# A change to a kernel

A Trainium2 kernel in raw Bass. Each change is traced through the code before it is run; then its result is given, and at the end why.

## The inputs

The reference program's inputs, by name, type and shape:

~~~text
x: float32 [128, 128, 384]
adj: bool [128, 128, 128]
L0_gnn_W: float32 [12, 384, 32]
L0_gnn_b: float32 [32]
L0_gnn_w_src: float32 [12, 32, 1]
L0_gnn_w_dst: float32 [12, 32, 1]
L0_gnn_H_w: float32 [384, 384]
L0_gnn_H_b: float32 [384]
L1_gnn_Wq: float32 [384, 384]
L1_gnn_bq: float32 [384]
L1_gnn_Wk: float32 [384, 384]
L1_gnn_bk: float32 [384]
L1_gnn_Wv: float32 [384, 384]
L1_gnn_bv: float32 [384]
L1_gnn_Wf: float32 [384, 384]
L1_gnn_bf: float32 [384]
~~~

## The kernel

This version passes the check below. Parts that the changes do not touch are left out, as marked.

~~~python
from contextlib import ExitStack
import concourse.bass as bass
from concourse import mybir
ALU = mybir.AluOpType
ACT = mybir.ActivationFunctionType
AX_X = mybir.AxisListType.X
F32 = mybir.dt.float32
BF16 = mybir.dt.bfloat16
F16 = mybir.dt.float16
I32 = mybir.dt.int32
RMAX = bass.bass_isa.ReduceOp.max
U8 = mybir.dt.uint8
P = 128
UNROLL = 4
EPS = 1e-5
MASKED0 = -999.0
NEG = -9e15
SLOPE = 0.2
PS = 1024.0
HS = 1024.0
W_TOP, V_TOP = 2.0 ** 13, 2.0 ** 5
W_H, W_G, W_Q, W_K, W_V, W_F, V0, V1, M_GB = range(9)
def program(nc, x, adj, W, b, w_src, w_dst, HwT, H_b, Wq, bq, Wk, bk, Wv, bv, Wf, bf, out):
    NB, N, D = x.shape
    E = b.shape[0]
    A = D // E
    HEADS = 6
    DH = D // HEADS
    KC = D // P
    HP = P // DH
    AB = 512 // N
    assert N == P and KC == 3 and A == 12 and E == 32 and HP == 2 and NB % UNROLL == 0
    SCALE = float(DH) ** -0.5
    with ExitStack() as ctx:
        def sb(name, shape, dt=F32):
            return ctx.enter_context(nc.sbuf_tensor(name, shape, dt))
        def sem(name):
            return ctx.enter_context(nc.semaphore(name))
# ... lines 39 to 46 left out
        fac = sb("fac", [P, 8])
        qkb = sb("qkb", [P, 2, KC])
        bvr = sb("bvr", [P, D])
        bfr = sb("bfr", [P, D])
        b0r = sb("b0r", [P, E])
# ... lines 52 to 54 left out
        sel_b = sb("sel_b", [96, P], BF16)
        hb = sb("hb", [96, D])
        hbp = sb("hbp", [96, D], BF16)
# ... lines 58 to 60 left out
        xin = sb("xin", [P, 4, D])
# ... lines 62 to 66 left out
        sg = sb("sg", [P, 2, D])
        hq = sb("hq", [P, 2, D])
        c0 = sb("c0", [P, 2, D])
        h0T = sb("h0T", [P, 2, 2, KC, N], F16)
        th = sb("th", [P, 2, D])
        ths = sb("ths", [P, 2, D])
        hp32 = sb("hp32", [P, 2, A, E])
        hp = sb("hp", [P, 2, 2, A, E + 1], F16)
        sd32 = sb("sd32", [P, 2 * A])
        sdn = sb("sdn", [P, 2, 3, 32], BF16)
        sdp = sb("sdp", [96, 2, N], BF16)
        u2 = sb("u2", [P, 2, A, N])
        lk = sb("lk", [P, 2, A, N])
        p0 = sb("p0", [P, 2, A, N])
        p0T = sb("p0T", [P, 2, 2, A, N], F16)
        mx0 = sb("mx0", [P, 2, A])
        rd0 = sb("rd0", [P, 2, A])
        feat = sb("feat", [P, 2, D])
        fneg = sb("fneg", [P, 2, D])
        fexp = sb("fexp", [P, 2, D])
        fg = sb("fg", [P, 2, D])
        eg = sb("eg", [P, 2, D])
        x1 = sb("x1", [P, 2, D])
        x1b = sb("x1b", [P, 2, D])
        h1 = sb("h1", [P, 2, D])
        h1T = sb("h1T", [P, 2, 2, KC, N], F16)
        qkT = sb("qkT", [P, 2, 2, KC, N])
        vp32 = sb("vp32", [P, 2, HEADS, DH])
        vp = sb("vp", [P, 2, 2, HEADS, DH + 1], F16)
        p1 = sb("p1", [P, 2, HP, KC, N])
        p1T = sb("p1T", [P, 2, 2, HP, KC, N], F16)
        mx1 = sb("mx1", [P, 2, HP, KC])
        mxn = sb("mxn", [P, 2, HP, KC])
        rd1 = sb("rd1", [P, 2, HEADS])
        cx = sb("cx", [P, 2, D])
        cxT = sb("cxT", [P, 2, 2, KC, N], F16)
        res = sb("res", [P, 2, D])
        bst = [sb(f"bst{i}", [P, 2, 6]) for i in range(2)]
        mv = [sb(f"mv{i}", [P, 2, 2]) for i in range(2)]
        ve = [sb(f"ve{i}", [P, 2, 1]) for i in range(2)]
        rstd = [sb(f"rstd{i}", [P, 2, 1]) for i in range(2)]
        nmr = [sb(f"nmr{i}", [P, 2, 1]) for i in range(2)]
        ps = ctx.enter_context(nc.psum_tensor("ps", [P, 8, 512], F32))
        def bank(i, n=N, k=KC):
            return ps[:, i, 0:k * n].rearrange("p (c n) -> p c n", n=n)
        B_H0T, B_GATE, B_H, B_SD, B_CTXT, B_OUT, B_PV1, B_PV0, B_H1T, B_V = 4, 4, 6, 3, 2, 0, 5, 5, 3, 7
        B_P1T, B_QK, B_P0T, B_SC = 0, 1, 4, 0
        Z_BANKS = (2, 3, 7)
        def w32(m):
            return (u2, p0, lk)[m // 2][:, m % 2, 0:KC * D // N, :].rearrange("p a n -> p (a n)").rearrange(
                "p (c n) -> p c n", n=D)
# ... lines 118 to 127 left out
        scales_done = sem("scales_done")
        weights_done = sem("weights_done")
        x_loaded = [sem(f"x_loaded{i}") for i in range(4)]
        adj_loaded = [sem(f"adj_loaded{i}") for i in range(4)]
        stored = [sem(f"stored{i}") for i in range(2)]
        names = """bn0_done aggr0_done ve0_done rstd0_done nmr0_done h0_done xh_done mask_done
            h0T_mm h0T_done H_mm th_done hp_done gate_mm tg_done ths_done sd32_done sdhi_done sdr1_done
            sdmid_done sdlo_done sdT_mm sd_done h0Th_done h1Th_done cxTh_done z_mm u2a_done u2_done lka_done lk_done mx0a_done mx0_done p0a_done p0_done
            p0Ta_mm p0T_mm p0Tah_done p0Th_done p0Ta_done p0T_done p1Th_done hph_done hpl_done vh_done vl_done pv0_mm rd0_done feat_done fneg_done fexp_done fg_done fc_done eg_done x1_done sg_done hq_done hg_done c0_done
            bn1_done aggr1_done ve1_done rstd1_done nmr1_done h1_done x1b_done h1T_mm h1T_done qk_mm qk_done
            v_mm v_done sc_mm mx1_done mxn_done p1_done p1T_mm p1T_done pv1_mm rd1_done cx_done cxT_mm cxT_done
            out_mm res_done""".split()
        s = {n: sem(n) for n in names}
        def after(eng, name, g):
            if not isinstance(g, int) or 0 <= g < NB:
                eng.wait_ge(s[name], g + 1)
        def steps(eng, body):
            def fixed(t):
                body(t, t % UNROLL, t // UNROLL, lambda k: 0 <= t - k < NB)
            for t in range(-1, 2 * UNROLL):
                fixed(t)
            with eng.Fori(2, NB // UNROLL - 1) as turn:
                for j in range(UNROLL):
                    body(turn * UNROLL + j, j, turn, lambda k: True)
            for t in range(NB - UNROLL, NB + 3):
                fixed(t)
        block = ctx.enter_context(nc.Block())
        @block.sync
        def _(sp):
            def load(g, slot):
                sp.dma_start(xin[:, slot, :], x[g]).then_inc(x_loaded[slot], 16)
                sp.dma_start(adj8[:, slot, :], adj[g]).then_inc(adj_loaded[slot], 16)
            def on_rows(v, rows):
                return v.rearrange("(o n) -> o n", o=1).to_broadcast([rows, v.shape[0]])
            load(0, 0)
            for n, (dst, src) in enumerate([
                    (w32(W_H), W), (w32(W_G), HwT), (w32(W_Q), Wq), (w32(W_K), Wk), (w32(W_V), Wv), (w32(W_F), Wf), (hb[:], on_rows(H_b, 96)), (b0r[:], on_rows(b, P)), (bvr[:], on_rows(bv, P)),
                    (w_ds[:, 0, :], on_rows(w_dst, P)), (w_ds[:, 1, :], on_rows(w_src, P)),
                    (qkb[:, 0, :], bq), (qkb[:, 1, :], bk), (bfr[:], on_rows(bf, P))]):
                sp.dma_start(dst, src).then_inc(w_loaded[n], 16)
            load(1, 1)
            def body(t, j, turn, live):
                if live(-2):
                    after(sp, "xh_done", t - 2)
                    after(sp, "mask_done", t - 2)
                    load(t + 2, (j + 2) % 4)
                if live(3):
                    after(sp, "res_done", t - 3)
                    sp.dma_start(out[t - 3], res[:, (j - 3) % 2, :]).then_inc(stored[(j - 3) % 2], 16)
            steps(sp, lambda t, j, turn, live: None if isinstance(t, int) and t < 0 else body(t, j, turn, live))
            for i in range(2):
                sp.wait_ge(stored[i], 16 * (NB // 2))
        @block.gpsimd
        def _(pool):
# ... lines 182 to 193 left out
            for r in range(3):
                for m, first in ((sel_d, 0), (one_s, A)):
# ... lines 196 to 198 left out
                    count += 1
                    pool.wait_ge(setup_pool, count)
                nc.gpsimd.affine_select(out=sel_b[:], in_=sel_b[:], compare_op=ALU.not_equal, fill=1.0,
                                        base=-32 * r, pattern=[[0, P]], channel_multiplier=1).then_inc(setup_pool, 1)
                count += 1
                pool.wait_ge(setup_pool, count)
            nc.gpsimd.memset(sdn[:], 0.0).then_inc(setup_pool, 1)
            pool.wait_ge(maxima_done, 1)
            nc.gpsimd.partition_all_reduce(wall[:], wmax[:], P, RMAX).then_inc(maxima_spread, 1)
            for n in (9, 10, 13):
                pool.wait_ge(w_loaded[n], 16)
            def body(t, j, turn, live):
                if live(1):
                    after(pool, "tg_done", t - 1)
                if live(0):
                    after(pool, "h0_done", t)
                    nc.gpsimd.tensor_tensor(xh[:, j % 2, :], xin[:, j, :], h0[:, j, :], ALU.add).then_inc(s["xh_done"], 1)
                if live(1):
                    g, i, k = t - 1, (j - 1) % 2, (j - 1) % 4
                    nc.gpsimd.tensor_scalar(sg[:, i, :], tg[:, i, :], 1.0, 0.5, ALU.add, ALU.mult).then_inc(s["sg_done"], 1)
                    nc.gpsimd.tensor_scalar(hq[:, i, :], h0[:, k, :], 1.0, 1.0, ALU.add, ALU.mult).then_inc(s["hq_done"], 1)
                    after(pool, "sg_done", g)
                    after(pool, "hq_done", g)
                    nc.gpsimd.tensor_tensor(hq[:, i, :], hq[:, i, :], sg[:, i, :], ALU.mult).then_inc(s["hg_done"], 1)
                    after(pool, "hg_done", g)
                    nc.gpsimd.tensor_tensor(c0[:, i, :], xh[:, i, :], hq[:, i, :], ALU.subtract).then_inc(s["c0_done"], 1)
                if live(2):
                    g, i = t - 2, (j - 2) % 2
                    after(pool, "ve1_done", g)
                    nc.gpsimd.tensor_tensor(rstd[1][:, i, :], ve[1][:, i, :], mhalf[:], ALU.pow).then_inc(s["rstd1_done"], 1)
                if live(0):
                    after(pool, "th_done", t)
                    after(pool, "sd32_done", t - 1)
                    nc.gpsimd.tensor_tensor(ths[:], th[:, j % 2, :].unsqueeze(1).to_broadcast([P, 2, D]), w_ds[:],
                                            ALU.mult).then_inc(s["ths_done"], 1)
                if live(-1):
                    g, i, k = t + 1, (j + 1) % 2, (j + 1) % 4
                    pool.wait_ge(adj_loaded[k], 16 * (turn + (1 if j == 3 else 0)) + 16)
                    after(pool, "sc_mm", g - 4)
                    after(pool, "ve0_done", g)
                    nc.gpsimd.tensor_tensor(rstd[0][:, i, :], ve[0][:, i, :], mhalf[:], ALU.pow).then_inc(s["rstd0_done"], 1)
                    nc.gpsimd.tensor_scalar(maskb[:, k, :], adj8[:, k, :], -1.0, -NEG, ALU.add,
                                            ALU.mult).then_inc(s["mask_done"], 1)
                if live(2):
                    g, i = t - 2, (j - 2) % 2
                    after(pool, "x1_done", g)
                    after(pool, "res_done", g - 2)
                    nc.gpsimd.tensor_tensor(x1b[:, i, :], x1[:, i, :], bfr[:], ALU.add).then_inc(s["x1b_done"], 1)
                if live(0):
                    after(pool, "hph_done", t)
                    nc.gpsimd.tensor_tensor(hp[:, j % 2, 1, :, 0:E], hp32[:, j % 2], hp[:, j % 2, 0, :, 0:E],
                                            ALU.subtract).then_inc(s["hpl_done"], 1)
                if live(2):
                    after(pool, "vh_done", t - 2)
                    nc.gpsimd.tensor_tensor(vp[:, j % 2, 1, :, 0:DH], vp32[:, j % 2], vp[:, j % 2, 0, :, 0:DH],
                                            ALU.subtract).then_inc(s["vl_done"], 1)
            steps(pool, body)
        @block.scalar
        def _(act):
            act.wait_ge(scales_done, 1)
            act.wait_ge(weights_done, 1)
            def body(t, j, turn, live):
                a, b_, c, d = t, t - 1, t - 2, t - 3
                i0, i1 = j % 2, (j + 1) % 2
                if live(2):
                    after(act, "fneg_done", c)
                    nc.scalar.activation(fexp[:, i0, :], fneg[:, i0, :], ACT.Exp).then_inc(s["fexp_done"], 1)
                if live(1):
                    after(act, "z_mm", b_)
                    after(act, "lk_done", b_ - 2)
                    after(act, "lka_done", b_ - 2)
                    nc.scalar.mul(u2[:, i1, 2 * AB:A, :], bank(Z_BANKS[2], k=AB), SLOPE).then_inc(s["u2_done"], 1)
                    nc.scalar.mul(u2[:, i1, 0:2 * AB, :],
                                  ps[:, Z_BANKS[0]:Z_BANKS[0] + 2, :].rearrange("p b (c n) -> p (b c) n", n=N),
                                  SLOPE).then_inc(s["u2a_done"], 1)
                if live(3):
                    after(act, "p1T_mm", d)
                    nc.scalar.mul(p1T[:, i1, 0], p1T_banks, PS).then_inc(s["p1Th_done"], 1)
                if live(0):
                    after(act, "H_mm", a)
                    after(act, "ths_done", a - 2)
                    nc.scalar.activation(th[:, i0, :], ps[:, B_H, 0:D], ACT.Tanh,
                                         scale=inv[:, W_H:W_H + 1]).then_inc(s["th_done"], 1)
                if live(2):
                    after(act, "nmr1_done", c)
                    after(act, "h1T_mm", c - 2)
                    nc.scalar.activation(h1[:, i0, :], x1[:, i0, :], ACT.Relu, bias=nmr[1][:, i0, :],
                                         scale=rstd[1][:, i0, :]).then_inc(s["h1_done"], 1)
                if live(0):
                    after(act, "gate_mm", a)
                    after(act, "sg_done", a - 2)
                    nc.scalar.activation(tg[:, i0, :], ps[:, B_GATE, 0:D], ACT.Tanh,
                                         scale=fac[:, W_G:W_G + 1]).then_inc(s["tg_done"], 1)
                if live(0):
                    after(act, "hp_done", a)
                    nc.scalar.copy(hp[:, i0, 0, :, 0:E], hp32[:, i0]).then_inc(s["hph_done"], 1)
                if live(2):
                    after(act, "h1T_mm", c)
                    nc.scalar.mul(h1T[:, i0, 0], bank(B_H1T), HS).then_inc(s["h1Th_done"], 1)
                if live(3):
                    after(act, "cxT_mm", d)
                    nc.scalar.copy(cxT[:, i1, 0], bank(B_CTXT)).then_inc(s["cxTh_done"], 1)
                if live(1):
                    after(act, "p0T_mm", b_ - 2)
                    for part, heads in heads_of.items():
                        after(act, f"mx0{part}_done", b_)
                        for h in range(heads.start, heads.stop):
                            last = nc.scalar.activation(p0[:, i1, h, :], lk[:, i1, h, :], ACT.Exp, bias=mx0[:, i1, h:h + 1])
                        last.then_inc(s[f"p0{part}_done"], 1)
                if live(-1):
                    after(act, "nmr0_done", t + 1)
                    after(act, "hq_done", t - 3)
                    after(act, "xh_done", t - 3)
                    nc.scalar.activation(h0[:, (j + 1) % 4, :], xin[:, (j + 1) % 4, :], ACT.Relu,
                                         bias=nmr[0][:, i1, :], scale=rstd[0][:, i1, :]).then_inc(s["h0_done"], 1)
                if live(0):
                    after(act, "sdT_mm", a)
                    after(act, "z_mm", a - 2)
                    nc.scalar.copy(sdp[:, i0, :], sdT_bank).then_inc(s["sd_done"], 1)
                if live(2):
                    after(act, "v_done", c)
                    nc.scalar.copy(vp[:, i0, 0, :, 0:DH], vp32[:, i0]).then_inc(s["vh_done"], 1)
                if live(1):
                    for part, heads in heads_of.items():
                        after(act, f"p0T{part}_mm", b_)
                        nc.scalar.mul(p0T[:, i1, 0, heads, :], p0T_banks[part], PS).then_inc(s[f"p0T{part}h_done"], 1)
                if live(2):
                    after(act, "mxn_done", c)
# ... lines 327 to 332 left out
                if live(-1):
                    after(act, "h0T_mm", t + 1)
                    nc.scalar.mul(h0T[:, i1, 0], bank(B_H0T), HS).then_inc(s["h0Th_done"], 1)
            steps(act, body)
        @block.vector
        def _(dve):
            count = 0
            def chain(instruction):
                nonlocal count
                count += 1
                instruction.then_inc(setup_dve, 1)
                dve.wait_ge(setup_dve, count)
# ... lines 345 to 383 left out
            def norm(k, src, g, i, between):
                nc.vector.bn_stats(bst[k][:, i, :], src).then_inc(s[f"bn{k}_done"], 1)
                after(dve, f"bn{k}_done", g)
                between()
                nc.vector.bn_aggr(mv[k][:, i, :], bst[k][:, i, :]).then_inc(s[f"aggr{k}_done"], 1)
                after(dve, f"aggr{k}_done", g)
                nc.vector.tensor_scalar(ve[k][:, i, :], mv[k][:, i, 1:2], EPS, None, ALU.add).then_inc(s[f"ve{k}_done"], 1)
            def norm_bias(k, g, i):
                after(dve, f"rstd{k}_done", g)
                nc.vector.scalar_tensor_tensor(nmr[k][:, i, :], mv[k][:, i, 0:1], -1.0, rstd[k][:, i, :],
                                               ALU.mult, ALU.mult).then_inc(s[f"nmr{k}_done"], 1)
            def low_part(name, low, source, scale, high, g):
                after(dve, f"{name}h_done", g)
                nc.vector.scalar_tensor_tensor(low, source, scale, high, ALU.mult,
                                               ALU.subtract).then_inc(s[f"{name}_done"], 1)
            pv1 = ps[:, B_PV1, 0:HEADS * (DH + 1)].rearrange("p (h e) -> p h e", e=DH + 1)
            def body(t, j, turn, live):
                a, b_, c, d = t, t - 1, t - 2, t - 3
                i0, i1 = j % 2, (j + 1) % 2
                if live(2):
                    pv = ps[:, B_PV0, 0:A * (E + 1)].rearrange("p (a e) -> p a e", e=E + 1)
                    after(dve, "pv0_mm", c)
                    nc.vector.reciprocal(rd0[:, i0, :], pv[:, :, E:E + 1]).then_inc(s["rd0_done"], 1)
                    after(dve, "rd0_done", c)
                    nc.vector.scalar_tensor_tensor(feat[:, i0, :].rearrange("p (a e) -> p a e", e=E), pv[:, :, 0:E],
                                                   inv[:, V0:V0 + 1], rd0[:, i0, :].unsqueeze(2).to_broadcast([P, A, E]),
                                                   ALU.mult, ALU.mult).then_inc(s["feat_done"], 1)
                    after(dve, "feat_done", c)
                    nc.vector.tensor_scalar(fneg[:, i0, :], feat[:, i0, :], 0.0, None, ALU.min).then_inc(s["fneg_done"], 1)
                if live(0):
                    low_part("h0T", h0T[:, i0, 1], bank(B_H0T), HS, h0T[:, i0, 0], a)
                if live(2):
                    after(dve, "c0_done", c)
                    nc.vector.scalar_tensor_tensor(fg[:, i0, :], feat[:, i0, :], 0.0, sg[:, i0, :], ALU.max,
                                                   ALU.mult).then_inc(s["fg_done"], 1)
                    after(dve, "fg_done", c)
                    nc.vector.tensor_tensor(fg[:, i0, :], fg[:, i0, :], c0[:, i0, :], ALU.add).then_inc(s["fc_done"], 1)
                    after(dve, "fexp_done", c)
                    nc.vector.tensor_tensor(eg[:, i0, :], fexp[:, i0, :], sg[:, i0, :], ALU.mult).then_inc(s["eg_done"], 1)
                    after(dve, "eg_done", c)
                    after(dve, "fc_done", c)
                    after(dve, "x1b_done", c - 2)
                    after(dve, "h1_done", c - 2)
                    nc.vector.tensor_tensor(x1[:, i0, :], eg[:, i0, :], fg[:, i0, :], ALU.add).then_inc(s["x1_done"], 1)
                def leaky_last():
                    if live(1):
                        after(dve, "u2_done", b_)
                        after(dve, "p0_done", b_ - 2)
                        nc.vector.scalar_tensor_tensor(lk[:, i1, 2 * AB:A, :], bank(Z_BANKS[2], k=AB), MASKED0,
                                                       u2[:, i1, 2 * AB:A, :], ALU.max, ALU.max).then_inc(s["lk_done"], 1)
                if live(2):
                    after(dve, "x1_done", c)
# ... lines 436 to 440 left out
                if live(1):
                    after(dve, "u2a_done", b_)
                    after(dve, "p0_done", b_ - 2)
                    nc.vector.scalar_tensor_tensor(
                        lk[:, i1, 0:2 * AB, :],
                        ps[:, Z_BANKS[0]:Z_BANKS[0] + 2, :].rearrange("p b (c n) -> p (b c) n", n=N), MASKED0,
                        u2[:, i1, 0:2 * AB, :], ALU.max, ALU.max).then_inc(s["lka_done"], 1)
                if live(2):
                    norm_bias(1, c, i0)
                def values():
                    if live(0):
                        after(dve, "th_done", a)
                        nc.vector.scalar_tensor_tensor(hp32[:, i0], ps[:, B_H, 0:D].rearrange("p (a e) -> p a e", e=E),
                                                       fac[:, W_H:W_H + 1], b0r[:].unsqueeze(1).to_broadcast([P, A, E]),
                                                       ALU.mult, ALU.add).then_inc(s["hp_done"], 1)
                if live(-1):
                    k = (j + 1) % 4
                    dve.wait_ge(x_loaded[k], 16 * (turn + (1 if j == 3 else 0)) + 16)
                    norm(0, xin[:, k, :], t + 1, i1, values)
                else:
                    values()
                if live(3):
                    after(dve, "pv1_mm", d)
                    nc.vector.reciprocal(rd1[:, i1, :], pv1[:, :, DH:DH + 1]).then_inc(s["rd1_done"], 1)
                    after(dve, "rd1_done", d)
                    nc.vector.tensor_tensor(cx[:, i1, :].rearrange("p (h e) -> p h e", e=DH), pv1[:, :, 0:DH],
                                            rd1[:, i1, :].unsqueeze(2).to_broadcast([P, HEADS, DH]),
                                            ALU.mult).then_inc(s["cx_done"], 1)
                if live(1):
                    after(dve, "lka_done", b_)
                    nc.vector.tensor_reduce(mx0[:, i1, 0:2 * AB], lk[:, i1, 0:2 * AB, :], AX_X, ALU.max,
                                            negate=True).then_inc(s["mx0a_done"], 1)
                if live(2):
                    low_part("h1T", h1T[:, i0, 1], bank(B_H1T), HS, h1T[:, i0, 0], c)
                if live(3):
                    low_part("cxT", cxT[:, i1, 1], bank(B_CTXT), 1.0, cxT[:, i1, 0], d)
                if live(1):
                    after(dve, "lk_done", b_)
                    nc.vector.tensor_reduce(mx0[:, i1, 2 * AB:A], lk[:, i1, 2 * AB:A, :], AX_X, ALU.max,
                                            negate=True).then_inc(s["mx0_done"], 1)
                if live(-1):
                    norm_bias(0, t + 1, i1)
                if live(0):
                    hi, mid, lo = (sdn[:, i0, r, 0:2 * A] for r in range(3))
                    after(dve, "ths_done", a)
                    nc.vector.tensor_reduce(sd32[:], ths[:].rearrange("p k (a e) -> p (k a) e", e=E), AX_X,
                                            ALU.add).then_inc(s["sd32_done"], 1)
                    after(dve, "sd32_done", a)
                    after(dve, "sdT_mm", a - 2)
# ... lines 490 to 493 left out
                    nc.vector.tensor_copy(mid, sd32[:]).then_inc(s["sdmid_done"], 1)
                    after(dve, "sdmid_done", a)
                    nc.vector.tensor_tensor(lo, sd32[:], mid, ALU.subtract).then_inc(s["sdlo_done"], 1)
                if live(2):
                    after(dve, "v_mm", c)
                    nc.vector.scalar_tensor_tensor(vp32[:, i0], ps[:, B_V, 0:D].rearrange("p (h e) -> p h e", e=DH),
                                                   fac[:, W_V:W_V + 1], bvr[:].rearrange("p (h e) -> p h e", e=DH),
                                                   ALU.mult, ALU.add).then_inc(s["v_done"], 1)
                if live(3):
                    after(dve, "out_mm", d)
                    after(dve, "x1b_done", d)
                    if not isinstance(d, int) or d >= 2:
                        dve.wait_ge(stored[i1], 32 * turn + 16 * ((j - 3) // 2))
                    nc.vector.scalar_tensor_tensor(res[:, i1, :], ps[:, B_OUT, 0:D], fac[:, W_F:W_F + 1], x1b[:, i1, :],
                                                   ALU.mult, ALU.add).then_inc(s["res_done"], 1)
                if live(2):
                    after(dve, "qk_mm", c)
                    nc.vector.scalar_tensor_tensor(qkT[:, i0, :, :, :],
                                                   ps[:, B_QK:B_QK + 2, 0:KC * N].rearrange("p b (c n) -> p b c n", n=N),
                                                   inv[:, W_Q:W_Q + 1], qkb[:].unsqueeze(3).to_broadcast([P, 2, KC, N]),
                                                   ALU.mult, ALU.add).then_inc(s["qk_done"], 1)
                if live(2):
                    scores = ps[:, B_SC:B_SC + 2, 0:KC * N].rearrange("p b (c n) -> p b c n", n=N)
                    after(dve, "sc_mm", c)
                    nc.vector.tensor_reduce(mx1[:, i0, :, :], scores, AX_X, ALU.max).then_inc(s["mx1_done"], 1)
                    after(dve, "mx1_done", c)
                    nc.vector.tensor_scalar(mxn[:, i0, :, :], mx1[:, i0, :, :], -SCALE, None, ALU.mult).then_inc(s["mxn_done"], 1)
                if live(1):
                    for part, heads in heads_of.items():
# ... lines 523 to 525 left out
        def _(pe):
# ... lines 527 to 529 left out
            def transposes(dst, src):
                for c in range(KC):
                    last = nc.tensor.transpose(dst[:, c, :], src[:, c * P:(c + 1) * P], ident[:])
                return last
            def values_of(dst, pT, v):
                mm(dst, pT[:, 0, :], v[:, 0, :], start=True, stop=False)
                mm(dst, pT[:, 0, :], v[:, 1, :], start=False, stop=False)
                return mm(dst, pT[:, 1, :], v[:, 0, :], start=False, stop=True)
            def project(dst, name, xT, w, g, start=True):
                after(pe, f"{name}h_done", g)
                for c in range(KC):
                    for n, part in enumerate((whi, wlo)):
                        mm(dst, xT[:, 0, c, :], part[:, w, c, :], start=(start and c == 0 and n == 0), stop=False)
                after(pe, f"{name}_done", g)
                for c in range(KC):
                    last = mm(dst, xT[:, 1, c, :], whi[:, w, c, :], start=False, stop=(c == KC - 1))
                return last
            def body(t, j, turn, live):
# ... lines 548 to 553 left out
                    last.then_inc(s["p1T_mm"], 1)
                if live(0):
                    project(ps[:, B_H, 0:D], "h0T", h0T[:, i0], W_H, a).then_inc(s["H_mm"], 1)
                if live(3):
                    after(pe, "p1T_done", d)
                    after(pe, "vl_done", d)
                    after(pe, "feat_done", c)
                    for h in range(HEADS):
                        last = values_of(ps[:, B_PV1, h * (DH + 1):(h + 1) * (DH + 1)],
                                         p1T[:, i1, :, h % 2, h // 2, :], vp[:, i1, :, h, :])
                    last.then_inc(s["pv1_mm"], 1)
                if live(0):
                    mm(ps[:, B_GATE, 0:D], sel_b[:], hbp[:], start=True, stop=False)
                    project(ps[:, B_GATE, 0:D], "h0T", h0T[:, i0], W_G, a, start=False).then_inc(s["gate_mm"], 1)
                if live(2):
                    after(pe, "h1_done", c)
                    after(pe, "lka_done", t - 1)
                    transposes(bank(B_H1T), h1[:, i0, :]).then_inc(s["h1T_mm"], 1)
                if live(3):
                    after(pe, "cx_done", d)
                    after(pe, "lka_done", t - 1)
                    transposes(bank(B_CTXT), cx[:, i1, :]).then_inc(s["cxT_mm"], 1)
                if live(2):
                    after(pe, "lk_done", t - 1)
                    project(ps[:, B_V, 0:D], "h1T", h1T[:, i0], W_V, c).then_inc(s["v_mm"], 1)
                if live(3):
                    project(ps[:, B_OUT, 0:D], "cxT", cxT[:, i1], W_F, d).then_inc(s["out_mm"], 1)
                if live(2):
                    for n, w in enumerate((W_Q, W_K)):
                        for m in range(KC):
# ... lines 584 to 586 left out
                                          h1T[:, i0, x, k, :], start=(n_ == 0),
                                          stop=(n_ == 3 * KC - 1))
                    last.then_inc(s["qk_mm"], 1)
                if live(0):
                    after(pe, "sdlo_done", a)
                    nc.tensor.transpose(sdT_bank, sdn[:, i0].rearrange("p r m -> p (r m)"), identb[:]).then_inc(s["sdT_mm"], 1)
                if live(1):
                    after(pe, "p0a_done", b_)
                    after(pe, "tg_done", a)
                    after(pe, "hp_done", a)
                    for h in range(A):
                        if h == 2 * AB:
                            after(pe, "p0_done", b_)
                        last = nc.tensor.transpose(bank(B_P0T + h // AB, k=AB)[:, h % AB, :], p0[:, i1, h, :], ident[:])
                        if h == 2 * AB - 1:
                            last.then_inc(s["p0Ta_mm"], 1)
                    last.then_inc(s["p0T_mm"], 1)
                if live(2):
                    after(pe, "res_done", t - 3)
                    after(pe, "qk_done", c)
                    mk = maskb[:, (j - 2) % 4, :].unsqueeze(1).to_broadcast([P, KC, N])
                    for n in range(HP):
# ... lines 609 to 614 left out
                if live(0):
                    after(pe, "sd_done", a)
                    after(pe, "mask_done", a)
                    after(pe, "v_done", t - 2)
                    mk = maskb[:, j, :].unsqueeze(1).to_broadcast([P, AB, N])
                    for n, z in enumerate(Z_BANKS):
                        zb = bank(z, k=AB)
# ... lines 622 to 626 left out
                if live(1):
                    after(pe, "p0Ta_done", b_)
                    after(pe, "hpl_done", b_)
                    for h in range(A):
                        if h == 2 * AB:
                            after(pe, "p0T_done", b_)
                        last = values_of(ps[:, B_PV0, h * (E + 1):(h + 1) * (E + 1)],
                                         p0T[:, i1, :, h, :], hp[:, i1, :, h, :])
                    last.then_inc(s["pv0_mm"], 1)
                if live(-1):
                    after(pe, "h0_done", t + 1)
# ... lines 638 to 641 left out
def kernel(x, adj, L0_gnn_W, L0_gnn_b, L0_gnn_w_src, L0_gnn_w_dst, L0_gnn_H_w, L0_gnn_H_b, L1_gnn_Wq, L1_gnn_bq,
# ... lines 643 to 647 left out
    def rows(w):
        return np.ascontiguousarray(np.asarray(w).reshape(3, 128, -1).transpose(1, 0, 2))
    def cols(v):
        return np.ascontiguousarray(np.asarray(v).reshape(3, 128).T)
    W = np.asarray(L0_gnn_W)
# ... lines 653 to 663 left out
    for name, v in arrays.items():
        drams[name] = nc.dram_tensor(f"in_{name}", v.shape, mb.dt.from_np(v.dtype), kind="ExternalInput").ap()
    shape = arrays["x"].shape
    out = nc.dram_tensor("out_x", shape, mb.dt.float32, kind="ExternalOutput").ap()
# ... lines 668 to 671 left out
~~~

## The check

Each version is built for the chip and then run in the instruction-level simulator with its race detector on. The run must end, and the outputs must be finite and agree with the reference within bounds. A version can fail by a data race, a semaphore race, a deadlock, NaN or inf, wrong values, a read of memory that it has not written, or a refusal by the build. The simulator fills memory that was never written with NaN and refuses most reads of bytes that still belong to an earlier tile. The race detector takes semaphore waits and drains, with what follows from them, as order. Queue order serves between TensorE's matmuls and transposes, except in the row-tile case below; on another engine it does not order a compute instruction's write after an earlier compute instruction's read, whatever the distance. It also counts as data races, when nothing orders them, two engines on one PSUM bank and 32-partition quadrant, reads included; two matmuls from different row tiles of one tiling mode into one bank and quadrant; and two Pool instructions in which different Q7 cores both read or both write the same 16 partitions, the cores being counted from each operand's start partition. A wait on an engine's compute instruction covers its earlier compute instructions. Most reads of SBUF or PSUM bytes last written under another tensor's name are refused, padding included.

## Change 1, to the kernel above

~~~diff
--- before.py
+++ after.py
@@ -70,6 +70,7 @@
         h0T = sb("h0T", [P, 2, 2, KC, N], F16)
         th = sb("th", [P, 2, D])
         ths = sb("ths", [P, 2, D])
+        hs = sb("hs", [P, 2, A, E])
         hp32 = sb("hp32", [P, 2, A, E])
         hp = sb("hp", [P, 2, 2, A, E + 1], F16)
         sd32 = sb("sd32", [P, 2 * A])
@@ -82,16 +83,16 @@
         mx0 = sb("mx0", [P, 2, A])
         rd0 = sb("rd0", [P, 2, A])
         feat = sb("feat", [P, 2, D])
-        fneg = sb("fneg", [P, 2, D])
+        fpos = sb("fpos", [P, 2, D])
         fexp = sb("fexp", [P, 2, D])
-        fg = sb("fg", [P, 2, D])
         eg = sb("eg", [P, 2, D])
         x1 = sb("x1", [P, 2, D])
         x1b = sb("x1b", [P, 2, D])
         h1 = sb("h1", [P, 2, D])
         h1T = sb("h1T", [P, 2, 2, KC, N], F16)
         qkT = sb("qkT", [P, 2, 2, KC, N])
-        vp32 = sb("vp32", [P, 2, HEADS, DH])
+        vs = sb("vs", [P, 2, D])
+        vp32 = sb("vp32", [P, 2, D])
         vp = sb("vp", [P, 2, 2, HEADS, DH + 1], F16)
         p1 = sb("p1", [P, 2, HP, KC, N])
         p1T = sb("p1T", [P, 2, 2, HP, KC, N], F16)
@@ -100,6 +101,7 @@
         rd1 = sb("rd1", [P, 2, HEADS])
         cx = sb("cx", [P, 2, D])
         cxT = sb("cxT", [P, 2, 2, KC, N], F16)
+        outs = sb("outs", [P, 2, D])
         res = sb("res", [P, 2, D])
         bst = [sb(f"bst{i}", [P, 2, 6]) for i in range(2)]
         mv = [sb(f"mv{i}", [P, 2, 2]) for i in range(2)]
@@ -109,7 +111,7 @@
         ps = ctx.enter_context(nc.psum_tensor("ps", [P, 8, 512], F32))
         def bank(i, n=N, k=KC):
             return ps[:, i, 0:k * n].rearrange("p (c n) -> p c n", n=n)
-        B_H0T, B_GATE, B_H, B_SD, B_CTXT, B_OUT, B_PV1, B_PV0, B_H1T, B_V = 4, 4, 6, 3, 2, 0, 5, 5, 3, 7
+        B_H0T, B_GATE, B_H, B_SD, B_CTXT, B_OUT, B_PV1, B_PV0, B_H1T, B_V = 4, 4, 6, 3, 4, 0, 5, 5, 3, 7
         B_P1T, B_QK, B_P0T, B_SC = 0, 1, 4, 0
         Z_BANKS = (2, 3, 7)
         def w32(m):
@@ -133,10 +135,10 @@
         names = """bn0_done aggr0_done ve0_done rstd0_done nmr0_done h0_done xh_done mask_done
             h0T_mm h0T_done H_mm th_done hp_done gate_mm tg_done ths_done sd32_done sdhi_done sdr1_done
             sdmid_done sdlo_done sdT_mm sd_done h0Th_done h1Th_done cxTh_done z_mm u2a_done u2_done lka_done lk_done mx0a_done mx0_done p0a_done p0_done
-            p0Ta_mm p0T_mm p0Tah_done p0Th_done p0Ta_done p0T_done p1Th_done hph_done hpl_done vh_done vl_done pv0_mm rd0_done feat_done fneg_done fexp_done fg_done fc_done eg_done x1_done sg_done hq_done hg_done c0_done
+            p0Ta_mm p0T_mm p0Tah_done p0Th_done p0Ta_done p0T_done p1Th_done hph_done hpl_done vh_done vl_done pv0_mm rd0_done feat_done fpos_done fexp_done elu_done eg_done x1_done sg_done hq_done hg_done c0_done
             bn1_done aggr1_done ve1_done rstd1_done nmr1_done h1_done x1b_done h1T_mm h1T_done qk_mm qk_done
             v_mm v_done sc_mm mx1_done mxn_done p1_done p1T_mm p1T_done pv1_mm rd1_done cx_done cxT_mm cxT_done
-            out_mm res_done""".split()
+            out_mm hs_done vs_done outs_done res_done""".split()
         s = {n: sem(n) for n in names}
         def after(eng, name, g):
             if not isinstance(g, int) or 0 <= g < NB:
@@ -207,6 +209,7 @@
             nc.gpsimd.partition_all_reduce(wall[:], wmax[:], P, RMAX).then_inc(maxima_spread, 1)
             for n in (9, 10, 13):
                 pool.wait_ge(w_loaded[n], 16)
+            pool.wait_ge(scales_done, 1)
             def body(t, j, turn, live):
                 if live(1):
                     after(pool, "tg_done", t - 1)
@@ -231,6 +234,10 @@
                     after(pool, "sd32_done", t - 1)
                     nc.gpsimd.tensor_tensor(ths[:], th[:, j % 2, :].unsqueeze(1).to_broadcast([P, 2, D]), w_ds[:],
                                             ALU.mult).then_inc(s["ths_done"], 1)
+                if live(0):
+                    after(pool, "hs_done", t)
+                    nc.gpsimd.tensor_tensor(hp32[:, j % 2], hs[:, j % 2], b0r[:].unsqueeze(1).to_broadcast([P, A, E]),
+                                            ALU.add).then_inc(s["hp_done"], 1)
                 if live(-1):
                     g, i, k = t + 1, (j + 1) % 2, (j + 1) % 4
                     pool.wait_ge(adj_loaded[k], 16 * (turn + (1 if j == 3 else 0)) + 16)
@@ -249,9 +256,20 @@
                     nc.gpsimd.tensor_tensor(hp[:, j % 2, 1, :, 0:E], hp32[:, j % 2], hp[:, j % 2, 0, :, 0:E],
                                             ALU.subtract).then_inc(s["hpl_done"], 1)
                 if live(2):
+                    after(pool, "vs_done", t - 2)
+                    nc.gpsimd.tensor_tensor(vp32[:, j % 2, :], vs[:, j % 2, :], bvr[:], ALU.add).then_inc(s["v_done"], 1)
+                if live(2):
                     after(pool, "vh_done", t - 2)
-                    nc.gpsimd.tensor_tensor(vp[:, j % 2, 1, :, 0:DH], vp32[:, j % 2], vp[:, j % 2, 0, :, 0:DH],
+                    nc.gpsimd.tensor_tensor(vp[:, j % 2, 1, :, 0:DH], vp32[:, j % 2, :].rearrange("p (h e) -> p h e", e=DH),
+                                            vp[:, j % 2, 0, :, 0:DH],
                                             ALU.subtract).then_inc(s["vl_done"], 1)
+                if live(3):
+                    after(pool, "x1b_done", t - 3)
+                    after(pool, "outs_done", t - 3)
+                    if not isinstance(t, int) or t - 3 >= 2:
+                        pool.wait_ge(stored[(j - 3) % 2], 32 * turn + 16 * ((j - 3) // 2))
+                    nc.gpsimd.tensor_tensor(res[:, (j - 3) % 2, :], outs[:, (j - 3) % 2, :], x1b[:, (j - 3) % 2, :],
+                                            ALU.add).then_inc(s["res_done"], 1)
             steps(pool, body)
         @block.scalar
         def _(act):
@@ -261,8 +279,8 @@
                 a, b_, c, d = t, t - 1, t - 2, t - 3
                 i0, i1 = j % 2, (j + 1) % 2
                 if live(2):
-                    after(act, "fneg_done", c)
-                    nc.scalar.activation(fexp[:, i0, :], fneg[:, i0, :], ACT.Exp).then_inc(s["fexp_done"], 1)
+                    after(act, "feat_done", c)
+                    nc.scalar.activation(fexp[:, i0, :], feat[:, i0, :], ACT.Exp).then_inc(s["fexp_done"], 1)
                 if live(1):
                     after(act, "z_mm", b_)
                     after(act, "lk_done", b_ - 2)
@@ -279,6 +297,9 @@
                     after(act, "ths_done", a - 2)
                     nc.scalar.activation(th[:, i0, :], ps[:, B_H, 0:D], ACT.Tanh,
                                          scale=inv[:, W_H:W_H + 1]).then_inc(s["th_done"], 1)
+                if live(0):
+                    nc.scalar.activation(hs[:, i0], ps[:, B_H, 0:D].rearrange("p (a e) -> p a e", e=E), ACT.Identity,
+                                         scale=fac[:, W_H:W_H + 1]).then_inc(s["hs_done"], 1)
                 if live(2):
                     after(act, "nmr1_done", c)
                     after(act, "h1T_mm", c - 2)
@@ -289,12 +310,12 @@
                     after(act, "sg_done", a - 2)
                     nc.scalar.activation(tg[:, i0, :], ps[:, B_GATE, 0:D], ACT.Tanh,
                                          scale=fac[:, W_G:W_G + 1]).then_inc(s["tg_done"], 1)
+                if live(2):
+                    after(act, "h1T_mm", c)
+                    nc.scalar.mul(h1T[:, i0, 0], bank(B_H1T), HS).then_inc(s["h1Th_done"], 1)
                 if live(0):
                     after(act, "hp_done", a)
                     nc.scalar.copy(hp[:, i0, 0, :, 0:E], hp32[:, i0]).then_inc(s["hph_done"], 1)
-                if live(2):
-                    after(act, "h1T_mm", c)
-                    nc.scalar.mul(h1T[:, i0, 0], bank(B_H1T), HS).then_inc(s["h1Th_done"], 1)
                 if live(3):
                     after(act, "cxT_mm", d)
                     nc.scalar.copy(cxT[:, i1, 0], bank(B_CTXT)).then_inc(s["cxTh_done"], 1)
@@ -305,6 +326,10 @@
                         for h in range(heads.start, heads.stop):
                             last = nc.scalar.activation(p0[:, i1, h, :], lk[:, i1, h, :], ACT.Exp, bias=mx0[:, i1, h:h + 1])
                         last.then_inc(s[f"p0{part}_done"], 1)
+                if live(2):
+                    after(act, "v_mm", c)
+                    nc.scalar.activation(vs[:, i0, :], ps[:, B_V, 0:D], ACT.Identity,
+                                         scale=fac[:, W_V:W_V + 1]).then_inc(s["vs_done"], 1)
                 if live(-1):
                     after(act, "nmr0_done", t + 1)
                     after(act, "hq_done", t - 3)
@@ -315,9 +340,13 @@
                     after(act, "sdT_mm", a)
                     after(act, "z_mm", a - 2)
                     nc.scalar.copy(sdp[:, i0, :], sdT_bank).then_inc(s["sd_done"], 1)
+                if live(3):
+                    after(act, "out_mm", d)
+                    nc.scalar.activation(outs[:, i1, :], ps[:, B_OUT, 0:D], ACT.Identity,
+                                         scale=fac[:, W_F:W_F + 1]).then_inc(s["outs_done"], 1)
                 if live(2):
                     after(act, "v_done", c)
-                    nc.scalar.copy(vp[:, i0, 0, :, 0:DH], vp32[:, i0]).then_inc(s["vh_done"], 1)
+                    nc.scalar.copy(vp[:, i0, 0, :, 0:DH], vp32[:, i0, :].rearrange("p (h e) -> p h e", e=DH)).then_inc(s["vh_done"], 1)
                 if live(1):
                     for part, heads in heads_of.items():
                         after(act, f"p0T{part}_mm", b_)
@@ -409,22 +438,21 @@
                                                    inv[:, V0:V0 + 1], rd0[:, i0, :].unsqueeze(2).to_broadcast([P, A, E]),
                                                    ALU.mult, ALU.mult).then_inc(s["feat_done"], 1)
                     after(dve, "feat_done", c)
-                    nc.vector.tensor_scalar(fneg[:, i0, :], feat[:, i0, :], 0.0, None, ALU.min).then_inc(s["fneg_done"], 1)
+                    nc.vector.tensor_scalar(fpos[:, i0, :], feat[:, i0, :], 0.0, None, ALU.max).then_inc(s["fpos_done"], 1)
                 if live(0):
                     low_part("h0T", h0T[:, i0, 1], bank(B_H0T), HS, h0T[:, i0, 0], a)
                 if live(2):
+                    after(dve, "fpos_done", c)
+                    after(dve, "fexp_done", c)
+                    nc.vector.scalar_tensor_tensor(eg[:, i0, :], fexp[:, i0, :], 1.0, fpos[:, i0, :], ALU.min,
+                                                   ALU.add).then_inc(s["elu_done"], 1)
+                    after(dve, "elu_done", c)
                     after(dve, "c0_done", c)
-                    nc.vector.scalar_tensor_tensor(fg[:, i0, :], feat[:, i0, :], 0.0, sg[:, i0, :], ALU.max,
-                                                   ALU.mult).then_inc(s["fg_done"], 1)
-                    after(dve, "fg_done", c)
-                    nc.vector.tensor_tensor(fg[:, i0, :], fg[:, i0, :], c0[:, i0, :], ALU.add).then_inc(s["fc_done"], 1)
-                    after(dve, "fexp_done", c)
-                    nc.vector.tensor_tensor(eg[:, i0, :], fexp[:, i0, :], sg[:, i0, :], ALU.mult).then_inc(s["eg_done"], 1)
+                    nc.vector.tensor_tensor(eg[:, i0, :], eg[:, i0, :], sg[:, i0, :], ALU.mult).then_inc(s["eg_done"], 1)
                     after(dve, "eg_done", c)
-                    after(dve, "fc_done", c)
                     after(dve, "x1b_done", c - 2)
                     after(dve, "h1_done", c - 2)
-                    nc.vector.tensor_tensor(x1[:, i0, :], eg[:, i0, :], fg[:, i0, :], ALU.add).then_inc(s["x1_done"], 1)
+                    nc.vector.tensor_tensor(x1[:, i0, :], eg[:, i0, :], c0[:, i0, :], ALU.add).then_inc(s["x1_done"], 1)
                 def leaky_last():
                     if live(1):
                         after(dve, "u2_done", b_)
@@ -447,18 +475,6 @@
                         u2[:, i1, 0:2 * AB, :], ALU.max, ALU.max).then_inc(s["lka_done"], 1)
                 if live(2):
                     norm_bias(1, c, i0)
-                def values():
-                    if live(0):
-                        after(dve, "th_done", a)
-                        nc.vector.scalar_tensor_tensor(hp32[:, i0], ps[:, B_H, 0:D].rearrange("p (a e) -> p a e", e=E),
-                                                       fac[:, W_H:W_H + 1], b0r[:].unsqueeze(1).to_broadcast([P, A, E]),
-                                                       ALU.mult, ALU.add).then_inc(s["hp_done"], 1)
-                if live(-1):
-                    k = (j + 1) % 4
-                    dve.wait_ge(x_loaded[k], 16 * (turn + (1 if j == 3 else 0)) + 16)
-                    norm(0, xin[:, k, :], t + 1, i1, values)
-                else:
-                    values()
                 if live(3):
                     after(dve, "pv1_mm", d)
                     nc.vector.reciprocal(rd1[:, i1, :], pv1[:, :, DH:DH + 1]).then_inc(s["rd1_done"], 1)
@@ -474,10 +490,17 @@
                     low_part("h1T", h1T[:, i0, 1], bank(B_H1T), HS, h1T[:, i0, 0], c)
                 if live(3):
                     low_part("cxT", cxT[:, i1, 1], bank(B_CTXT), 1.0, cxT[:, i1, 0], d)
-                if live(1):
-                    after(dve, "lk_done", b_)
-                    nc.vector.tensor_reduce(mx0[:, i1, 2 * AB:A], lk[:, i1, 2 * AB:A, :], AX_X, ALU.max,
-                                            negate=True).then_inc(s["mx0_done"], 1)
+                def maximum_last():
+                    if live(1):
+                        after(dve, "lk_done", b_)
+                        nc.vector.tensor_reduce(mx0[:, i1, 2 * AB:A], lk[:, i1, 2 * AB:A, :], AX_X, ALU.max,
+                                                negate=True).then_inc(s["mx0_done"], 1)
+                if live(-1):
+                    k = (j + 1) % 4
+                    dve.wait_ge(x_loaded[k], 16 * (turn + (1 if j == 3 else 0)) + 16)
+                    norm(0, xin[:, k, :], t + 1, i1, maximum_last)
+                else:
+                    maximum_last()
                 if live(-1):
                     norm_bias(0, t + 1, i1)
                 if live(0):
@@ -494,18 +517,6 @@
                     nc.vector.tensor_copy(mid, sd32[:]).then_inc(s["sdmid_done"], 1)
                     after(dve, "sdmid_done", a)
                     nc.vector.tensor_tensor(lo, sd32[:], mid, ALU.subtract).then_inc(s["sdlo_done"], 1)
-                if live(2):
-                    after(dve, "v_mm", c)
-                    nc.vector.scalar_tensor_tensor(vp32[:, i0], ps[:, B_V, 0:D].rearrange("p (h e) -> p h e", e=DH),
-                                                   fac[:, W_V:W_V + 1], bvr[:].rearrange("p (h e) -> p h e", e=DH),
-                                                   ALU.mult, ALU.add).then_inc(s["v_done"], 1)
-                if live(3):
-                    after(dve, "out_mm", d)
-                    after(dve, "x1b_done", d)
-                    if not isinstance(d, int) or d >= 2:
-                        dve.wait_ge(stored[i1], 32 * turn + 16 * ((j - 3) // 2))
-                    nc.vector.scalar_tensor_tensor(res[:, i1, :], ps[:, B_OUT, 0:D], fac[:, W_F:W_F + 1], x1b[:, i1, :],
-                                                   ALU.mult, ALU.add).then_inc(s["res_done"], 1)
                 if live(2):
                     after(dve, "qk_mm", c)
                     nc.vector.scalar_tensor_tensor(qkT[:, i0, :, :, :],
@@ -554,6 +565,9 @@
                     last.then_inc(s["p1T_mm"], 1)
                 if live(0):
                     project(ps[:, B_H, 0:D], "h0T", h0T[:, i0], W_H, a).then_inc(s["H_mm"], 1)
+                if live(0):
+                    mm(ps[:, B_GATE, 0:D], sel_b[:], hbp[:], start=True, stop=False)
+                    project(ps[:, B_GATE, 0:D], "h0T", h0T[:, i0], W_G, a, start=False).then_inc(s["gate_mm"], 1)
                 if live(3):
                     after(pe, "p1T_done", d)
                     after(pe, "vl_done", d)
@@ -562,22 +576,17 @@
                         last = values_of(ps[:, B_PV1, h * (DH + 1):(h + 1) * (DH + 1)],
                                          p1T[:, i1, :, h % 2, h // 2, :], vp[:, i1, :, h, :])
                     last.then_inc(s["pv1_mm"], 1)
-                if live(0):
-                    mm(ps[:, B_GATE, 0:D], sel_b[:], hbp[:], start=True, stop=False)
-                    project(ps[:, B_GATE, 0:D], "h0T", h0T[:, i0], W_G, a, start=False).then_inc(s["gate_mm"], 1)
                 if live(2):
                     after(pe, "h1_done", c)
                     after(pe, "lka_done", t - 1)
                     transposes(bank(B_H1T), h1[:, i0, :]).then_inc(s["h1T_mm"], 1)
-                if live(3):
-                    after(pe, "cx_done", d)
-                    after(pe, "lka_done", t - 1)
-                    transposes(bank(B_CTXT), cx[:, i1, :]).then_inc(s["cxT_mm"], 1)
                 if live(2):
                     after(pe, "lk_done", t - 1)
                     project(ps[:, B_V, 0:D], "h1T", h1T[:, i0], W_V, c).then_inc(s["v_mm"], 1)
                 if live(3):
-                    project(ps[:, B_OUT, 0:D], "cxT", cxT[:, i1], W_F, d).then_inc(s["out_mm"], 1)
+                    after(pe, "cx_done", d)
+                    after(pe, "tg_done", t)
+                    transposes(bank(B_CTXT), cx[:, i1, :]).then_inc(s["cxT_mm"], 1)
                 if live(2):
                     for n, w in enumerate((W_Q, W_K)):
                         for m in range(KC):
@@ -587,13 +596,14 @@
                                           h1T[:, i0, x, k, :], start=(n_ == 0),
                                           stop=(n_ == 3 * KC - 1))
                     last.then_inc(s["qk_mm"], 1)
+                if live(3):
+                    project(ps[:, B_OUT, 0:D], "cxT", cxT[:, i1], W_F, d).then_inc(s["out_mm"], 1)
                 if live(0):
                     after(pe, "sdlo_done", a)
                     nc.tensor.transpose(sdT_bank, sdn[:, i0].rearrange("p r m -> p (r m)"), identb[:]).then_inc(s["sdT_mm"], 1)
                 if live(1):
                     after(pe, "p0a_done", b_)
-                    after(pe, "tg_done", a)
-                    after(pe, "hp_done", a)
+                    after(pe, "hs_done", a)
                     for h in range(A):
                         if h == 2 * AB:
                             after(pe, "p0_done", b_)
@@ -602,7 +612,7 @@
                             last.then_inc(s["p0Ta_mm"], 1)
                     last.then_inc(s["p0T_mm"], 1)
                 if live(2):
-                    after(pe, "res_done", t - 3)
+                    after(pe, "outs_done", t - 3)
                     after(pe, "qk_done", c)
                     mk = maskb[:, (j - 2) % 4, :].unsqueeze(1).to_broadcast([P, KC, N])
                     for n in range(HP):
@@ -615,7 +625,7 @@
                 if live(0):
                     after(pe, "sd_done", a)
                     after(pe, "mask_done", a)
-                    after(pe, "v_done", t - 2)
+                    after(pe, "vs_done", t - 2)
                     mk = maskb[:, j, :].unsqueeze(1).to_broadcast([P, AB, N])
                     for n, z in enumerate(Z_BANKS):
                         zb = bank(z, k=AB)
~~~

### Trace

1. Hunks in order.
 - Buffers: `hs`, `vs`, `outs` are added; `fneg` becomes `fpos`; `fg` goes; `vp32` becomes `[P, 2, D]`.
 - `B_CTXT` moves from bank 2 to bank 4.
 - Semaphores: `fpos_done`, `elu_done`, `hs_done`, `vs_done`, `outs_done` come in; `fneg_done`, `fg_done`, `fc_done` go.
 - Pool: one wait on `scales_done`; bias adds into `hp32`, `vp32`, `res`, the last with the `stored` wait.
 - ACT: Exp reads `feat`; three Identity evacuations of banks 6, 7, 0; `h1Th` moves before `hph`.
 - DVE: ELU is rewritten; `values`, the V and the output evacuations go; the last `mx0` maximum moves inside norm 0.
 - PE: gate moves before pv1, cxT after V, OUT after QK; waits become `hs_done`, `outs_done`, `vs_done`, and `tg_done` moves to cxT.

2. Is the ELU value the same? Before: `exp(min(f,0))*sg + max(f,0)*sg + c0`. Now: `(min(exp(f),1)+max(f,0))*sg + c0`. For f=-1 both give 0.368*sg+c0; for f=2 both give 3*sg+c0. Exp of a positive f overflows only near 88. `feat` is a softmax average of projected, normalised rows, so that size is not indicated. Values agree.

3. ELU buffers, c and c-2 in one slot. `feat` c+2 overwrites what Exp c read: DVE passed `after(dve, "fexp_done", c)`. `fexp` c overwrites what elu c-2 read: ACT waits `feat_done` c, issued after DVE waited `elu_done` c-2. `fpos` c overwrites what elu c-2 read, which the same wait closes. `eg` is read and written in place after `elu_done`; x1 waits `eg_done`; the next elu follows DVE's own `x1_done` wait. `sg` and `c0` are read after `c0_done`, and pool rewrites them only after its `ve1_done` wait, where ve1 follows x1. No gap.

4. `hs`. ACT issues it after `H_mm` a was waited for th. Slot reuse: the hp add a-2 read it, and ACT waited `hp_done` a-2 before hph. `hp32` reuse has two readers: ACT hph a-2, closed by pool's `hph_done` wait, and pool's own hpl a-2. Queue order does not serve on Pool, so is that second read ordered? Pool waits `hs_done` t; ACT waited `H_mm` t; PE issued it after pv0 of t-2 in trip t-1, which waited `hpl_done` t-2. Closed by that chain.

5. `vs` and `vp32`. `vs` c follows ACT's `v_done` c-2 wait. The pool write of `vp32` c follows `vh_done` c-2. Its own vl c-2 is reached by `vs_done` c, `v_mm` c, then PE's `vl_done` d wait in pv1, which precedes V. Both reads are ordered.

6. `outs`. At trip t ACT overwrites slot d, read by res d-2 on pool in trip t-2. Steady state: ACT waited `hp_done` t, later than that res. Does the drain hold, where hp is not live? At t=NB+2, d=NB-1 needs res NB-3, issued in pool trip NB. ACT waited `v_done` NB-1 in trip NB+1, a pool instruction after it. At NB+1, `v_done` NB-2 from trip NB covers res NB-4 of trip NB-1. The tail holds as well.

7. `res` against the store. At t=5, j=1, turn=1: slot 0, threshold 32+16*(-1)=16, so the store of graph 0 is complete. At t=6: slot 1, 32+16*(-1)=16. At t=9 (turn 2, j=1): 48, three stores of slot 0 (0, 2, 4), due before graph 6. The next store on that semaphore waits `res_done`, so a threshold is met by one set of increments. `x1b` rewriting waits `res_done` g-2.

8. Bank 4 now holds h0T, gate, cxT and p0T. cxT at t waits `tg_done` t, and the gate matmul had waited `h0T_done`, so both earlier contents are read. p0T then writes bank 4; OUT earlier waited `cxTh_done` and `cxT_done` d. Earlier p0T readers are covered by `p0Ta_done` and `p0T_done` in pv0 of t-1. At t=1 and t=2 cxT is not live, so who orders p0T after tg? PE waits `p0a_done` b_, and ACT issues p0 after tg of the same trip, so it covers tg. In the tail `tg_done` NB is skipped, but no gate is produced there, and the last p0T is read before pv0 ends.

9. Bank 6: th and hs are both ACT reads, `hs_done` covers both, and p0T's third group waits for it. DVE no longer reads H. The Trainium skill (PSUM page) makes two engines on one bank and quadrant a collision, reads included. DVE's prior bank 6 read, p0T low part, is before `H_mm`.

10. Bank 7: V waits `lk_done` t-1; vs reads; z waits `vs_done` t-2. Bank 0: OUT follows pv1's `p1T_done` wait; scores wait `outs_done`. Banks 1 and 2: QK now precedes OUT; bank 2's z readers are covered by `lka_done` t-1 in the h1T block (lka itself waited `u2a_done`), bank 1 by `p1T_done`. Bank 5: p0T comes after cxT's `cx_done` wait. At t=1 z waits for old z readers through `p0_done` 0. No pair is left open.

11. DVE lost `th_done`, `v_mm`, `out_mm`, `x1b_done` d and `stored`. Did others lean on them? nmr0 for t+1 reuses a slot ACT read in trip t-2; `fexp_done` c covers it, and at t=1 `h0Th_done` 1 does. sd32 a overwrites what sdlo a-1 read: `ths_done` a leads to `H_mm` a, after PE's `sdlo_done` a-1 wait. qkT is behind `qk_mm`, cx behind `pv1_mm`. The moved `mx0` write follows `p0_done` b_-2. All still stand.

12. Deadlock, one middle trip. ACT: th, hs, h1, tg, h1Th, hph. hph needs pool hp, which needs `ve1_done`, th and hs only. PE V needs h1Th (now before hph) and h1T low, which needs pv1, already issued. cxT then needs tg; cxTh follows. DVE passes cxT low, then `mx0`, then norm 0; ACT p0, vs, h0, sd; PE had issued OUT before sdT, so outs runs; pool v frees vh. Scores need outs and qk; pv0 needs p0T low after mxn. There is no cycle.

13. Legality and sources. Pool's new operands are all SBUF, starting at partition 0; Identity reads fp32 PSUM on ACT. Pool reads `b0r` and `bvr`, loads 7 and 8, under `scales_done`; DVE's waits for those loads, and the increment of `scales_done`, are among the omitted lines (partly left out: body, kernel). DVE read both tensors before. Net SBUF growth is 6144 bytes per partition; the total cannot be formed, and the printed large buffers sit well below the limit.

14. Nothing found fails. The riskiest new access is the cxT transpose into bank 4, closed by `after(pe, "tg_done", t)`. The remaining doubt is the unseen order behind `scales_done`. The forecast is a pass.

Verdict before the run: it passes the check (chance of passing: 86 in 100).

### Result

The version passed the check.

## Why change 1 passed

A near version failed with a data race:

~~~text
RaceCondition: Single-core race (core 0)
READ(fpos) without proper synchronization with prior op WRITE(fpos) which is DVE instruction #79, but this READ is only synchronized with DVE instructions through #78.
Prior Instruction I-2109 : DVE TensorScalarPtr wait:S[feat_done]>=1 out=[dt.float32@fpos_set:[[768, 128], [1, 384]]] in=[dt.float32@feat_set:[[768, 128], [1, 384]], 0] op0=AluOpType.max reverse0=False op1=AluOpType.bypass reverse1=False apply_transpose=False is_tensor_scalar_addr=False is_scalar_tensor_tensor=False is_tensor_tensor_scan=False negate_second_output=False  update:S[fpos_done]++1
[cut]
~~~

From that version to this one:

~~~diff
--- before.py
+++ after.py
@@ -443,4 +443,5 @@
                     low_part("h0T", h0T[:, i0, 1], bank(B_H0T), HS, h0T[:, i0, 0], a)
                 if live(2):
+                    after(dve, "fpos_done", c)
                     after(dve, "fexp_done", c)
                     nc.vector.scalar_tensor_tensor(eg[:, i0, :], fexp[:, i0, :], 1.0, fpos[:, i0, :], ALU.min,
~~~

The easiest place to break is the rewritten ELU. DVE writes `fpos` with `tensor_scalar(fpos[:, i0, :], ..., ALU.max)`, then reads it in the `scalar_tensor_tensor` that increments `elu_done`. The other wait before that read, `after(dve, "fexp_done", c)`, proves little about it. ACT's Exp now waits `feat_done` and reads `feat`, so Exp can finish while the `fpos` write is still open. In the old code Exp read `fneg`, so `fexp_done` covered that write.

The line that holds the order is `after(dve, "fpos_done", c)`. The near version lacks only it. Its message names DVE instruction #79, waiting `feat_done` and updating `fpos_done`, and says the read is synchronized only through #78, likely the `feat` instruction. That matches the `fexp_done` chain exactly.

The deciding rule, that DVE queue order does not cover a read after a write, comes from the message. The Vector engine page of the Trainium skill agrees that the DRAIN does not make this safe and a semaphore is needed. It also says one intervening DVE op removed the stale read it measured. The h0T `low_part` intervenes only while `live(0)`, so the last trips lack it. The chip effect was not run.

The elu result, `eg`, and the final add each have their own waits.

The trace in hindsight. The forecast was right. Step 3 was the deciding place but closed only partly: it traces slot reuse of `feat`, `fexp`, `fpos` and `eg`, then says "No gap" without quoting `fpos_done` for the read after the write in the same trip.

Step 12 is false in "needs `ve1_done`, th and hs only": before the `hp32` add, Pool also waits `tg_done` t-1, `h0_done` t and `sd32_done` t-1, among others. The three named come from earlier trips, and the others are for Pool's own instructions ahead of it in the same trip, so no cycle arises. Step 12 also puts `mx0` before norm 0; in a middle trip it runs inside norm 0, after `bn_stats`, as step 1 says, and this makes no cycle either.

Recounted and right: step 7's 16, 16 and 48; step 13's 6144 bytes (three buffers of 3072 added, one removed). Step 13's order behind `scales_done` rested on left-out lines, and its space remark on a guess; the pass settles both for the build and simulator.

To carry over. When another engine's instruction, and with it its wait, is repointed from a DVE result to that result's source, its completion alone no longer covers the DVE write it used to read, unless that engine waited for the write otherwise. Check that each later DVE reader of such a write is ordered after it: by a wait on the write's own semaphore or on that of a later DVE compute instruction, by a chain of waits through another engine that waited for the write, or by a drain between the two.
